# A change to a kernel

A Trainium2 kernel in Tile for eight cores. Each change is traced through the code before it is run; then its result is given, and at the end why.

## The inputs

From the reference program:

~~~python
kernel_name = 'mk_vit_tower_d1_tok_img512_r4_93eed6'
~~~

The reference program's inputs, by name, type and shape, before any split over the cores:

~~~text
x: bfloat16 [16, 3, 96, 96]
L0_tok_w: bfloat16 [128, 768]
L0_tok_b: bfloat16 [128]
L0_attn_w_q_u: bfloat16 [128, 512]
L0_attn_w_k_u: bfloat16 [128, 512]
L0_attn_w_v_u: bfloat16 [128, 512]
L0_attn_w_q_c: bfloat16 [128, 512]
L0_attn_w_k_c: bfloat16 [128, 512]
L0_attn_w_v_c: bfloat16 [128, 512]
L0_attn_w_out: bfloat16 [512, 128]
L0_ffn_Wg: bfloat16 [128, 8]
L0_ffn_W1: bfloat16 [8, 128, 512]
L0_ffn_b1: bfloat16 [8, 512]
L0_ffn_W2: bfloat16 [8, 512, 128]
L0_ffn_b2: bfloat16 [8, 128]
~~~

## The kernel

This version passes the check below.

~~~python
import concourse.bass as bass
from concourse import mybir
BF = mybir.dt.bfloat16
F32 = mybir.dt.float32
U32 = mybir.dt.uint32
ACT = mybir.ActivationFunctionType
ALU = mybir.AluOpType
AX = mybir.AxisListType
NEG = -1.0e30
EPS = 1e-5
def input_shard_spec():
    return {"x": (("core_a", "core_b", "hbm"), None, None, None)}
def kernel(tc, ins, outs):
    nc = tc.nc
    with (
        tc.sbuf_pool(name="sb", bufs=1) as sb,
        tc.psum_pool(name="ps", bufs=1) as ps,
        tc.manual_schedule(),
    ):
        _body(tc, nc, ins, outs, sb, ps)
def _body(tc, nc, ins, outs, sb, ps):
    x = ins["x"]
    out = outs[0]
    PE, DVE, AC, PL, SP = nc.tensor, nc.vector, nc.scalar, nc.gpsimd, nc.sync
    def f2(t):
        return t.rearrange("p a b -> p (a b)")
    def S(name, shape, dt=BF):
        return sb.tile(shape, dt, name=name)
    def P(name, shape, bank, dt=F32):
        return ps.tile(shape, dt, name=name, offset=bank * 2048)
    def mm(o, l, r, start, stop):
        PE.matmul(o, l, r, start=start, stop=stop, skip_group_check=True)
    w_sb = S("w_sb", [128, 784])
    x_sb = S("x_sb", [64, 12, 96])
    SP.dma_start(out=w_sb[:, 0:768], in_=ins["L0_tok_w"][:, :])
    xv = x[:, :, :, :].rearrange("b c (hp ph) w -> c b ph hp w", ph=16)
    ones1 = S("ones1", [128, 128])
    DVE.memset(ones1[:], 1.0)
    DVE.memset(x_sb[32:64].rearrange("p a b -> p (a b)").bitcast(U32), 0x3F803F80)
    def load_x(e, c, b):
        e.dma_start(out=x_sb[16 * c:16 * c + 16, 6 * b:6 * b + 6, :], in_=xv[c, b])
    load_x(AC, 0, 0)
    load_x(SP, 1, 0)
    load_x(AC, 2, 0)
    load_x(SP, 1, 1)
    load_x(AC, 2, 1)
    AC.preload_act_table_set("natural_log_exp_and_others")
    wts = {}
    for nme in ["k_u", "q_u", "v_u", "q_c", "k_c", "v_c"]:
        wts[nme] = S("w" + nme, [128, 512])
        SP.dma_start(out=wts[nme][:], in_=ins["L0_attn_w_" + nme][:, :])
    wo = S("wo", [128, 4, 128])
    SP.dma_start(out=wo[:], in_=ins["L0_attn_w_out"][:, :].rearrange("(c p) e -> p c e", p=128))
    w1 = S("w1", [128, 8, 512])
    w2 = S("w2", [128, 32, 128])
    w1v = ins["L0_ffn_W1"][:, :, :].rearrange("e d f -> d e f")
    w2v = ins["L0_ffn_W2"][:, :, :].rearrange("e (fb f) d -> f (e fb) d", f=128)
    for hlf in range(2):
        SP.dma_start(out=w1[:, 4 * hlf:4 * hlf + 4, :], in_=w1v[:, 4 * hlf:4 * hlf + 4, :])
    for hlf in range(2):
        SP.dma_start(out=w2[:, 16 * hlf:16 * hlf + 16, :], in_=w2v[:, 16 * hlf:16 * hlf + 16, :])
    ident = S("ident", [128, 128])
    cmat = S("cmat", [128, 129])
    onesm = S("onesm", [128, 128])
    zero1 = S("zero1", [128, 1])
    maskc = S("maskc", [128, 4, 36])
    masks = S("masks", [128, 4, 36])
    maska = S("maska", [128, 36])
    maskr = S("maskr", [128, 36])
    a_bd = S("a_bd", [128, 8, 128])
    p_bd = S("p_bd", [128, 8, 72])
    vT = S("vT", [128, 4, 2, 64])
    sq = S("sq", [128, 2, 64])
    b1t = S("b1t", [128, 128])
    b2t = S("b2t", [128, 128])
    two72 = S("two72", [128, 72])
    sel = S("sel", [128, 32, 144])
    epst = S("epst", [128, 1], F32)
    wg = S("wg", [128, 8])
    mhalf = S("mhalf", [72, 1], F32)
    PL.memset(mhalf[:], -0.5)
    DVE.memset(zero1[:], 0.0)
    DVE.memset(w_sb[:, 768:784], 0.0)
    DVE.memset(cmat[:, 128:129], 1.0 / 128)
    DVE.memset(epst[:], EPS)
    DVE.memset(onesm[:], 1.0 / 128)
    DVE.memset(sq[:], 0.0)
    PL.affine_select(
        out=ident[:], in_=ones1[:], pattern=[[-1, 128]], compare_op=ALU.is_equal,
        fill=0.0, base=0, channel_multiplier=1,
    )
    PL.dma_start(out=w_sb[:, 768:769], in_=ins["L0_tok_b"][:].unsqueeze(1))
    load_x(PL, 0, 1)
    DVE.tensor_scalar(cmat[:, 0:128], ident[:], 1.0 / 128, None, ALU.subtract)
    DVE.memset(a_bd[:], 0.0)
    DVE.memset(p_bd[:], 0.0)
    DVE.memset(vT[:], 0.0)
    for im in range(2):
        sl = slice(64 * im, 64 * im + 64)
        PL.affine_select(
            out=masks[sl], in_=zero1[sl].unsqueeze(1).broadcast_to([64, 4, 36]),
            pattern=[[0, 4], [-1, 36]], compare_op=ALU.is_gt, fill=NEG, base=0, channel_multiplier=1,
        )
    for im in range(2):
        sl = slice(64 * im, 64 * im + 64)
        PL.affine_select(
            out=maska[sl], in_=ones1[sl, 0:36], pattern=[[1, 36]], compare_op=ALU.is_ge,
            fill=0.0, base=0, channel_multiplier=-1,
        )
    for im in range(2):
        sl = slice(64 * im, 64 * im + 64)
        PL.affine_select(
            out=maskc[sl], in_=zero1[sl].unsqueeze(1).broadcast_to([64, 4, 36]),
            pattern=[[0, 4], [-1, 36]], compare_op=ALU.is_ge, fill=NEG, base=0, channel_multiplier=1,
        )
    PL.memset(b1t[:], 0.0)
    PL.memset(b2t[:], 0.0)
    PL.memset(two72[:], 2.0)
    PL.dma_start(out=wg[:], in_=ins["L0_ffn_Wg"][:, :])
    PL.dma_start(out=b1t[0:32, :], in_=ins["L0_ffn_b1"][:, :].rearrange("e (fb f) -> (e fb) f", f=128))
    PL.dma_start(out=b2t[0:8, :], in_=ins["L0_ffn_b2"][:, :])
    ndum = [0]
    def warm(n, bank):
        dm = P(f"dm{ndum[0]}", [128, 128], bank)
        ndum[0] += 1
        for _ in range(n):
            mm(dm[:], ones1[:], ones1[:], True, True)
    warm(20, 7)
    wT = S("wT", [64, 16, 129])
    wview = w_sb[:, :].rearrange("e (m q) -> e q m", q=16)
    qord = list(range(1, 16)) + [0]
    for g in range(6):
        qs = qord[3 * g:3 * g + 3]
        pw = P(f"pwT{g}", [64, 3, 129], g)
        for j, q in enumerate(qs):
            mm(pw[0:49, j, :], wview[:, q], cmat[:], True, True)
        dst = wT[0:49, qs[0]:qs[0] + len(qs), :]
        if g % 2 == 0:
            DVE.tensor_copy(dst, pw[0:49, 0:len(qs)])
        else:
            AC.copy(dst, pw[0:49, 0:len(qs)])
    xq = x_sb[:, :, :].rearrange("p bh (wp q) -> p q (bh wp)", q=16)
    warm(10, 7)
    hT = P("hT", [128, 72], 6)
    for i, q in enumerate(qord):
        mm(hT[:], wT[0:49, q, 0:128], xq[0:49, q], i == 0, i == 15)
    hc = S("hc", [128, 72])
    sqv = sq[:, :, 0:36]
    AC.activation(sqv, hT[:].rearrange("p (a b) -> p a b", a=2), ACT.Square)
    DVE.tensor_copy(hc[:], hT[:])
    acc = P("acc", [72, 129], 7)
    def residual(lo, hi):
        for i in range(lo, hi):
            mm(acc[:], xq[0:49, qord[i]], wT[0:49, qord[i], :], i == 0, False)
    pj = {}
    def proj(nme, bank):
        pt = P("p" + nme, [128, 4, 72], bank)
        for blk in range(4):
            mm(pt[:, blk, :], wts[nme][:, 128 * blk:128 * blk + 128], hc[:], True, True)
        pj[nme] = pt
    residual(0, 6)
    varp = P("varp", [128, 73], 4)
    mm(varp[:, 0:72], onesm[:], sqv, True, True)
    mm(varp[:, 72:73], sq[:].rearrange("p a b -> p (a b)"), onesm[:, 0:1], True, True)
    proj("k_u", 0)
    proj("q_u", 2)
    proj("v_u", 1)
    proj("q_c", 5)
    proj("k_c", 6)
    proj("v_c", 3)
    residual(6, 16)
    lnv = S("lnv", [128, 73], F32)
    rst = S("rst", [128, 73], F32)
    AC.activation(lnv[:], varp[:], ACT.Ln, bias=epst[:])
    AC.activation(rst[:], lnv[:], ACT.Exp, scale=-0.5)
    rcol = rst[:, 72:73]
    qk = {n: S("s" + n, [128, 4, 72]) for n in ["k_u", "q_u", "v_u", "q_c", "k_c"]}
    rb = rst[:, 0:72].unsqueeze(1).broadcast_to([128, 4, 72])
    DVE.tensor_scalar(qk["k_u"][:], pj["k_u"][:], 1.0 / 16, None, ALU.mult)
    DVE.tensor_tensor(qk["q_u"][:], pj["q_u"][:], rb, ALU.mult)
    AC.copy(qk["v_u"][:], pj["v_u"][:])
    AC.preload_act_table_set("exp_and_others")
    PL.tensor_scalar(maskr[:], maska[:], rcol, None, ALU.mult)
    DVE.tensor_tensor(qk["q_c"][:], pj["q_c"][:], rb, ALU.mult)
    DVE.tensor_tensor(qk["k_c"][:], pj["k_c"][:], rb, ALU.mult)
    def scores(p, hp, lname, rname, start):
        for hh in range(4):
            for im in range(2):
                mm(
                    p[64 * im:64 * im + 36, 36 * hh:36 * hh + 36],
                    qk[lname][64 * hp:64 * hp + 64, hh, 36 * im:36 * im + 36],
                    qk[rname][64 * hp:64 * hp + 64, hh, 36 * im:36 * im + 36],
                    start, True,
                )
    sg = P("sg", [128, 2, 512], 0)
    for hp in range(2):
        mm(sg[:, hp, 0:144], ident[:], f2(masks[:]), True, False)
    for hp in range(2):
        scores(sg[:, hp, :], hp, "k_u", "q_u", False)
    aps = []
    for hp, bank in ((0, 2), (1, 4)):
        a = P(f"ap{hp}", [128, 144], bank)
        scores(a, hp, "v_u", "q_c", True)
        aps.append(a)
    th = S("th", [128, 2, 4, 36])
    for hp in range(2):
        AC.activation(f2(th[:, hp]), sg[:, hp, 0:144], ACT.Tanh, scale=rcol)
    for hp in range(2):
        for im in range(2):
            sl = slice(64 * im, 64 * im + 36)
            DVE.tensor_tensor(
                a_bd[sl, 4 * hp:4 * hp + 4, 64 * im:64 * im + 36],
                aps[hp][sl].rearrange("p (b c) -> p b c", b=4),
                maskr[sl].unsqueeze(1).broadcast_to([36, 4, 36]),
                ALU.mult,
            )
    AC.copy(vT[:, :, :, 0:36], pj["v_c"][:].rearrange("p a (b c) -> p a b c", b=2))
    scp = []
    def causal(hp, bank):
        p = P(f"sc{hp}", [128, 144], bank)
        scp.append(p)
        mm(p[:], ident[:], f2(maskc[:]), True, False)
        scores(p, hp, "q_c", "k_c", False)
    causal(0, 6)
    warm(8, 3)
    sus = []
    for hp, bank in ((0, 5), (1, 4)):
        su = P(f"su{hp}", [128, 4, 36], bank)
        for hh in range(4):
            mm(su[:, hh, :], a_bd[:, 4 * hp + hh, :], ones1[:, 0:36], True, False)
            mm(su[:, hh, :], a_bd[:, 4 * hp + hh, :], th[:, hp, hh, :], False, True)
        sus.append(su)
    causal(1, 2)
    vw = S("vw", [128, 8, 128])
    vwps = []
    for hp in range(2):
        vwp = P(f"vwp{hp}", [128, 4, 128], hp)
        for hh in range(4):
            mm(
                vwp[:, hh, :],
                vT[64 * hp:64 * hp + 64, hh].rearrange("p a b -> p (a b)"),
                wo[64 * hp:64 * hp + 64, hh, :], True, True,
            )
        vwps.append(vwp)
    wgp = P("wgp", [128, 8], 3)
    mm(wgp[:], cmat[:, 0:128], wg[:], True, True)
    t2 = S("t2", [128, 2, 144], F32)
    u = S("u", [128, 2, 144], F32)
    z = S("z", [128, 2, 144], F32)
    m = S("m", [128, 2, 4], F32)
    d = S("d", [128, 2, 4, 36], F32)
    pe = S("pe", [128, 2, 4, 36])
    sm = S("sm", [128, 2, 4], F32)
    rs = S("rs", [128, 2, 4], F32)
    pn = S("pn", [128, 2, 4, 36])
    for hp in range(2):
        AC.activation(t2[:, hp], f2(sus[hp][:]), ACT.Tanh, scale=1.0 / 32)
    for hp in range(2):
        AC.activation(vw[:, 4 * hp:4 * hp + 4], vwps[hp][:], ACT.Copy, scale=rcol)
    zv = [z[:, hp].rearrange("p (h k) -> p h k", k=36) for hp in range(2)]
    for hp in range(2):
        DVE.scalar_tensor_tensor(u[:, hp], t2[:, hp], 1.0, f2(sus[hp][:]), ALU.add, ALU.mult)
    for hp in range(2):
        DVE.scalar_tensor_tensor(z[:, hp], u[:, hp], -0.25, scp[hp][:], ALU.mult, ALU.add)
    for hp in range(2):
        DVE.tensor_reduce(m[:, hp], zv[hp], AX.X, ALU.max)
    for hp in range(2):
        DVE.tensor_tensor(d[:, hp], zv[hp], m[:, hp].unsqueeze(2).broadcast_to([128, 4, 36]), ALU.subtract)
        AC.activation(pe[:, hp], d[:, hp], ACT.Exp, scale=0.125)
    wgc = S("wgc", [128, 8])
    DVE.tensor_copy(wgc[:], wgp[:])
    for hp in range(2):
        DVE.tensor_reduce(sm[:, hp], pe[:, hp], AX.X, ALU.add)
    for hp in range(2):
        DVE.reciprocal(rs[:, hp], sm[:, hp])
    for hp in range(2):
        DVE.tensor_tensor(pn[:, hp], pe[:, hp], rs[:, hp].unsqueeze(2).broadcast_to([128, 4, 36]), ALU.mult)
    PL.tensor_copy(sel[:], ident[:, 0:32].unsqueeze(2).broadcast_to([128, 32, 144]))
    warm(40, 0)
    ptps = [P(f"ptp{im}", [128, 8, 36], (3, 5)[im]) for im in range(2)]
    for hp in range(2):
        for hh in range(4):
            for im in range(2):
                mm(ptps[im][64 * im:64 * im + 36, 4 * hp + hh, :], pn[:, hp, hh, :],
                   ident[:, 64 * im:64 * im + 36], True, True)
    DVE.tensor_copy(p_bd[0:36, :, 0:36], ptps[0][0:36])
    AC.copy(p_bd[64:100, :, 36:72], ptps[1][64:100])
    AC.preload_act_table_set("gelu_and_others")
    for h in range(8):
        mm(acc[:, 0:128], p_bd[:, h, :], vw[:, h, :], False, h == 7)
    h2T = P("h2T", [128, 72], 0)
    mm(h2T[:], ident[:], hc[:], True, False)
    for h in range(8):
        mm(h2T[:], vw[:, h, :], p_bd[:, h, :], False, h == 7)
    groups = [(1, 1, 3), (2, 2, 3), (4, 2, 3), (6, 1, 3), (0, 2, 3), (2, 2, 3), (4, 1, 2)]
    b0s = [sum(nb * per for _, nb, per in groups[:i]) for i in range(len(groups))]
    fps = {}
    def bias(gi):
        bank, nb, per = groups[gi]
        fps[gi] = P(f"f{gi}", [128, nb, 512], bank)
        for k in range(nb):
            s0 = b0s[gi] + k * per
            mm(fps[gi][:, k, 0:144 * per], b1t[:], f2(sel[:, s0:s0 + per, :]), True, False)
    st6 = S("st6", [72, 6], F32)
    mv = S("mv", [72, 2], F32)
    rs2 = S("rs2", [72, 1], F32)
    h2s = S("h2s", [72, 128])
    mcol = S("mcol", [72, 1], F32)
    h2Ts = S("h2Ts", [128, 72])
    vare = S("vare", [72, 1], F32)
    mx8 = S("mx8", [72, 8], F32)
    dl = S("dl", [72, 1], F32)
    tr = S("tr", [72, 1], F32)
    ih = S("ih", [72, 72])
    ihn = S("ihn", [72, 72])
    dg = S("dg", [72, 2, 72])
    xT = S("xT", [128, 144])
    DVE.bn_stats(st6[:], acc[:, 0:128])
    DVE.bn_aggr(mv[:], st6[:])
    DVE.tensor_scalar(vare[:], mv[:, 1:2], EPS, None, ALU.add)
    PL.tensor_tensor(rs2[:], vare[:], mhalf[:], ALU.pow)
    DVE.tensor_copy(h2Ts[:], h2T[:])
    bias(0)
    lg = P("lg", [72, 8], 0)
    mm(lg[:], h2Ts[:], wgc[:], True, True)
    DVE.tensor_scalar(h2s[:], acc[:, 0:128], mv[:, 0:1], None, ALU.subtract)
    DVE.max(mx8[:], lg[:])
    DVE.scalar_tensor_tensor(dl[:], mx8[:, 0:1], mx8[:, 1:2], rs2[:], ALU.subtract, ALU.mult)
    AC.activation(tr[:], dl[:], ACT.Tanh, scale=0.5)
    DVE.tensor_scalar(ih[:], ident[0:72, 0:72], rs2[:], 0.5, ALU.mult, ALU.mult)
    DVE.tensor_scalar(ihn[:], ident[0:72, 0:72], rs2[:], -0.5, ALU.mult, ALU.mult)
    bias(1)
    bias(2)
    bias(3)
    DVE.scalar_tensor_tensor(dg[:, 0, :], ih[:], tr[:], ih[:], ALU.mult, ALU.add)
    DVE.scalar_tensor_tensor(dg[:, 1, :], ihn[:], tr[:], ih[:], ALU.mult, ALU.add)
    xTp = P("xTp", [128, 144], 0)
    mm(xTp[:], h2s[:], f2(dg[:]), True, True)
    DVE.tensor_copy(xT[:], xTp[:])
    DVE.tensor_copy(mcol[:], acc[:, 128:129])
    def ffn1(gi):
        bank, nb, per = groups[gi]
        for j in range(nb * per):
            blk = b0s[gi] + j
            mm(fps[gi][:, j // per, 144 * (j % per):144 * (j % per) + 144],
               w1[:, blk // 4, 128 * (blk % 4):128 * (blk % 4) + 128], xT[:], False, True)
    def gelu(gi):
        bank, nb, per = groups[gi]
        n = nb * per
        g = S(f"g{gi}", [128, n, 144])
        AC.activation(g[:].rearrange("p (a b) c -> p a (b c)", a=nb), fps[gi][:, :, 0:144 * per], ACT.Gelu)
        gs = S(f"gs{gi}", [128, n, 72])
        DVE.tensor_tensor(gs[:], g[:, :, 0:72], g[:, :, 72:144], ALU.add)
        return gs
    def ffn2(gi, gs):
        bank, nb, per = groups[gi]
        for j in range(nb * per):
            blk = b0s[gi] + j
            mm(acc[:, 0:128], gs[:, j, :], w2[:, blk, :], False, blk == 31)
    for gi in range(4):
        ffn1(gi)
    gss = [gelu(gi) for gi in range(4)]
    mm(acc[:, 0:128], two72[:], b2t[:], False, False)
    ffn2(0, gss[0])
    for gi in range(4, 7):
        bias(gi)
        ffn1(gi)
        gss.append(gelu(gi))
        if gi < 6:
            ffn2(gi - 3, gss[gi - 3])
    for gi in range(3, 7):
        ffn2(gi, gss[gi])
    ob = S("ob", [72, 128])
    DVE.tensor_scalar(ob[:], acc[:, 0:128], mcol[:], None, ALU.add)
    every = S("every", [72, 8, 128])
    with tc.collective(replica_groups=[list(range(8))], shared_outs=[every[:]], sems=1) as cc:
        (recv,) = cc.sems
        inc = cc.remote_dma_broadcast_einops(every[:], ob[:], remote_sem=recv, repeat="R p f -> S p R f")
        cc.wait_inc(recv, inc, acquire=[every[:]])
    SP.dma_start(out=out[:, :, :].flatten().rearrange("(r p f) -> p r f", r=8, p=72), in_=every[:])
~~~

## The check

Each version is built for the chip and then run in the instruction-level simulator with its race detector on. The run must end, and the outputs must be finite and agree with the reference within bounds. A version can fail by a data race, a semaphore race, a deadlock, NaN or inf, wrong values, a read of memory that it has not written, or a refusal by the build. The simulator fills memory that was never written with NaN and refuses most reads of bytes that still belong to an earlier tile. Tile gives a tile its slot at its first write; tiles of one tag take their slots in the order in which the code first writes them, while other ready work may be reordered; a deadlock over slots is found when the kernel is built.

## Change 1, to the kernel above

~~~diff
--- before.py
+++ after.py
@@ -8,6 +8,8 @@
 AX = mybir.AxisListType
 NEG = -1.0e30
 EPS = 1e-5
+EPS_HI = 0.0179443359375
+EPS_LO = -5.5789947509765625e-05
 def input_shard_spec():
     return {"x": (("core_a", "core_b", "hbm"), None, None, None)}
 def kernel(tc, ins, outs):
@@ -92,6 +94,12 @@
     PL.dma_start(out=w_sb[:, 768:769], in_=ins["L0_tok_b"][:].unsqueeze(1))
     load_x(PL, 0, 1)
     DVE.tensor_scalar(cmat[:, 0:128], ident[:], 1.0 / 128, None, ALU.subtract)
+    mrs = S("mrs", [128, 72])
+    epsr = S("epsr", [128, 1])
+    DVE.memset(mrs[:], 0.0)
+    DVE.memset(epsr[:], 0.0)
+    DVE.memset(epsr[0:1], EPS_HI)
+    DVE.memset(epsr[32:33], EPS_LO)
     DVE.memset(a_bd[:], 0.0)
     DVE.memset(p_bd[:], 0.0)
     DVE.memset(vT[:], 0.0)
@@ -128,9 +136,11 @@
     warm(20, 7)
     wT = S("wT", [64, 16, 129])
     wview = w_sb[:, :].rearrange("e (m q) -> e q m", q=16)
-    qord = list(range(1, 16)) + [0]
-    for g in range(6):
-        qs = qord[3 * g:3 * g + 3]
+    qord = list(range(2, 16)) + [0, 1]
+    g0 = 0
+    for g, gn in enumerate([3, 3, 3, 3, 2, 2]):
+        qs = qord[g0:g0 + gn]
+        g0 += gn
         pw = P(f"pwT{g}", [64, 3, 129], g)
         for j, q in enumerate(qs):
             mm(pw[0:49, j, :], wview[:, q], cmat[:], True, True)
@@ -140,7 +150,6 @@
         else:
             AC.copy(dst, pw[0:49, 0:len(qs)])
     xq = x_sb[:, :, :].rearrange("p bh (wp q) -> p q (bh wp)", q=16)
-    warm(10, 7)
     hT = P("hT", [128, 72], 6)
     for i, q in enumerate(qord):
         mm(hT[:], wT[0:49, q, 0:128], xq[0:49, q], i == 0, i == 15)
@@ -148,17 +157,15 @@
     sqv = sq[:, :, 0:36]
     AC.activation(sqv, hT[:].rearrange("p (a b) -> p a b", a=2), ACT.Square)
     DVE.tensor_copy(hc[:], hT[:])
-    acc = P("acc", [72, 129], 7)
-    def residual(lo, hi):
-        for i in range(lo, hi):
-            mm(acc[:], xq[0:49, qord[i]], wT[0:49, qord[i], :], i == 0, False)
+    hlo = S("hlo", [128, 72])
+    DVE.tensor_tensor(hlo[:], hT[:], hc[:], ALU.subtract)
+    warm(7, 7)
     pj = {}
     def proj(nme, bank):
         pt = P("p" + nme, [128, 4, 72], bank)
         for blk in range(4):
             mm(pt[:, blk, :], wts[nme][:, 128 * blk:128 * blk + 128], hc[:], True, True)
         pj[nme] = pt
-    residual(0, 6)
     varp = P("varp", [128, 73], 4)
     mm(varp[:, 0:72], onesm[:], sqv, True, True)
     mm(varp[:, 72:73], sq[:].rearrange("p a b -> p (a b)"), onesm[:, 0:1], True, True)
@@ -168,7 +175,10 @@
     proj("q_c", 5)
     proj("k_c", 6)
     proj("v_c", 3)
-    residual(6, 16)
+    mrow = P("mrow", [1, 72], 7)
+    for i, q in enumerate(qord):
+        mm(mrow[:], wT[0:49, q, 128:129], xq[0:49, q], i == 0, i == 15)
+    warm(8, 4)
     lnv = S("lnv", [128, 73], F32)
     rst = S("rst", [128, 73], F32)
     AC.activation(lnv[:], varp[:], ACT.Ln, bias=epst[:])
@@ -181,7 +191,9 @@
     AC.copy(qk["v_u"][:], pj["v_u"][:])
     AC.preload_act_table_set("exp_and_others")
     PL.tensor_scalar(maskr[:], maska[:], rcol, None, ALU.mult)
+    PL.tensor_copy(sel[:], ident[:, 0:32].unsqueeze(2).broadcast_to([128, 32, 144]))
     DVE.tensor_tensor(qk["q_c"][:], pj["q_c"][:], rb, ALU.mult)
+    DVE.tensor_copy(mrs[0:1], mrow[:])
     DVE.tensor_tensor(qk["k_c"][:], pj["k_c"][:], rb, ALU.mult)
     def scores(p, hp, lname, rname, start):
         for hh in range(4):
@@ -214,6 +226,10 @@
                 maskr[sl].unsqueeze(1).broadcast_to([36, 4, 36]),
                 ALU.mult,
             )
+    wos = S("wos", [128, 4], F32)
+    womn = S("womn", [128, 4])
+    DVE.tensor_reduce(wos[:], wo[:], AX.X, ALU.add)
+    DVE.tensor_scalar(womn[:], wos[:], -1.0 / 128, None, ALU.mult)
     AC.copy(vT[:, :, :, 0:36], pj["v_c"][:].rearrange("p a (b c) -> p a b c", b=2))
     scp = []
     def causal(hp, bank):
@@ -236,14 +252,19 @@
     for hp in range(2):
         vwp = P(f"vwp{hp}", [128, 4, 128], hp)
         for hh in range(4):
+            vh = vT[64 * hp:64 * hp + 64, hh].rearrange("p a b -> p (a b)")
+            mm(vwp[:, hh, :], vh, wo[64 * hp:64 * hp + 64, hh, :], True, False)
+            mm(vwp[:, hh, :], vh, womn[64 * hp:64 * hp + 64, hh:hh + 1].broadcast_to([64, 128]), False, True)
+        vwps.append(vwp)
+    wgp = P("wgp", [128, 16], 3)
+    mm(wgp[:, 0:8], cmat[:, 0:128], wg[:], True, True)
+    for hp in range(2):
+        for hh in range(4):
             mm(
-                vwp[:, hh, :],
+                wgp[:, 8 + 4 * hp + hh:9 + 4 * hp + hh],
                 vT[64 * hp:64 * hp + 64, hh].rearrange("p a b -> p (a b)"),
-                wo[64 * hp:64 * hp + 64, hh, :], True, True,
+                womn[64 * hp:64 * hp + 64, hh:hh + 1], True, True,
             )
-        vwps.append(vwp)
-    wgp = P("wgp", [128, 8], 3)
-    mm(wgp[:], cmat[:, 0:128], wg[:], True, True)
     t2 = S("t2", [128, 2, 144], F32)
     u = S("u", [128, 2, 144], F32)
     z = S("z", [128, 2, 144], F32)
@@ -268,15 +289,20 @@
         DVE.tensor_tensor(d[:, hp], zv[hp], m[:, hp].unsqueeze(2).broadcast_to([128, 4, 36]), ALU.subtract)
         AC.activation(pe[:, hp], d[:, hp], ACT.Exp, scale=0.125)
     wgc = S("wgc", [128, 8])
-    DVE.tensor_copy(wgc[:], wgp[:])
+    DVE.tensor_copy(wgc[:], wgp[:, 0:8])
+    vwm = S("vwm", [128, 8])
+    DVE.tensor_scalar(vwm[:], wgp[:, 8:16], rcol, -1.0, ALU.mult, ALU.mult)
     for hp in range(2):
         DVE.tensor_reduce(sm[:, hp], pe[:, hp], AX.X, ALU.add)
     for hp in range(2):
         DVE.reciprocal(rs[:, hp], sm[:, hp])
     for hp in range(2):
         DVE.tensor_tensor(pn[:, hp], pe[:, hp], rs[:, hp].unsqueeze(2).broadcast_to([128, 4, 36]), ALU.mult)
-    PL.tensor_copy(sel[:], ident[:, 0:32].unsqueeze(2).broadcast_to([128, 32, 144]))
-    warm(40, 0)
+    warm(36, 5)
+    acc = P("acc", [72, 129], 7)
+    mm(acc[:, 0:128], hc[:], ident[:], True, False)
+    mm(acc[:, 0:128], hlo[:], ident[:], False, False)
+    mm(acc[:, 128:129], two72[:], epsr[:], True, True)
     ptps = [P(f"ptp{im}", [128, 8, 36], (3, 5)[im]) for im in range(2)]
     for hp in range(2):
         for hh in range(4):
@@ -301,29 +327,25 @@
         for k in range(nb):
             s0 = b0s[gi] + k * per
             mm(fps[gi][:, k, 0:144 * per], b1t[:], f2(sel[:, s0:s0 + per, :]), True, False)
-    st6 = S("st6", [72, 6], F32)
-    mv = S("mv", [72, 2], F32)
+    ss = S("ss", [72, 1], F32)
+    sq2 = S("sq2", [72, 129])
     rs2 = S("rs2", [72, 1], F32)
     h2s = S("h2s", [72, 128])
-    mcol = S("mcol", [72, 1], F32)
     h2Ts = S("h2Ts", [128, 72])
-    vare = S("vare", [72, 1], F32)
     mx8 = S("mx8", [72, 8], F32)
     dl = S("dl", [72, 1], F32)
     tr = S("tr", [72, 1], F32)
     ih = S("ih", [72, 72])
     ihn = S("ihn", [72, 72])
     dg = S("dg", [72, 2, 72])
-    xT = S("xT", [128, 144])
-    DVE.bn_stats(st6[:], acc[:, 0:128])
-    DVE.bn_aggr(mv[:], st6[:])
-    DVE.tensor_scalar(vare[:], mv[:, 1:2], EPS, None, ALU.add)
-    PL.tensor_tensor(rs2[:], vare[:], mhalf[:], ALU.pow)
+    xT = S("xT", [128, 2, 72])
+    AC.activation(sq2[:], acc[:], ACT.Square, scale=128 ** -0.5, accum_out=ss[:])
+    PL.tensor_tensor(rs2[:], ss[:], mhalf[:], ALU.pow)
     DVE.tensor_copy(h2Ts[:], h2T[:])
+    DVE.tensor_copy(h2s[:], acc[:, 0:128])
     bias(0)
     lg = P("lg", [72, 8], 0)
     mm(lg[:], h2Ts[:], wgc[:], True, True)
-    DVE.tensor_scalar(h2s[:], acc[:, 0:128], mv[:, 0:1], None, ALU.subtract)
     DVE.max(mx8[:], lg[:])
     DVE.scalar_tensor_tensor(dl[:], mx8[:, 0:1], mx8[:, 1:2], rs2[:], ALU.subtract, ALU.mult)
     AC.activation(tr[:], dl[:], ACT.Tanh, scale=0.5)
@@ -331,19 +353,23 @@
     DVE.tensor_scalar(ihn[:], ident[0:72, 0:72], rs2[:], -0.5, ALU.mult, ALU.mult)
     bias(1)
     bias(2)
-    bias(3)
+    for h in range(8):
+        mm(acc[:, 0:128], p_bd[:, h, :], vwm[:, h:h + 1].broadcast_to([128, 128]), False, False)
+    mm(acc[:, 0:128], mrs[:], ones1[:], False, False)
+    mm(acc[:, 0:128], two72[:], b2t[:], False, False)
     DVE.scalar_tensor_tensor(dg[:, 0, :], ih[:], tr[:], ih[:], ALU.mult, ALU.add)
     DVE.scalar_tensor_tensor(dg[:, 1, :], ihn[:], tr[:], ih[:], ALU.mult, ALU.add)
-    xTp = P("xTp", [128, 144], 0)
-    mm(xTp[:], h2s[:], f2(dg[:]), True, True)
-    DVE.tensor_copy(xT[:], xTp[:])
-    DVE.tensor_copy(mcol[:], acc[:, 128:129])
+    xTps = [P(f"xTp{i}", [128, 72], (0, 6)[i]) for i in range(2)]
+    for i in range(2):
+        mm(xTps[i][:], h2s[:], dg[:, i], True, True)
+    AC.copy(xT[:, 0], xTps[0][:])
+    DVE.tensor_copy(xT[:, 1], xTps[1][:])
     def ffn1(gi):
         bank, nb, per = groups[gi]
         for j in range(nb * per):
             blk = b0s[gi] + j
             mm(fps[gi][:, j // per, 144 * (j % per):144 * (j % per) + 144],
-               w1[:, blk // 4, 128 * (blk % 4):128 * (blk % 4) + 128], xT[:], False, True)
+               w1[:, blk // 4, 128 * (blk % 4):128 * (blk % 4) + 128], f2(xT[:]), False, True)
     def gelu(gi):
         bank, nb, per = groups[gi]
         n = nb * per
@@ -358,9 +384,10 @@
             blk = b0s[gi] + j
             mm(acc[:, 0:128], gs[:, j, :], w2[:, blk, :], False, blk == 31)
     for gi in range(4):
+        if gi == 3:
+            bias(3)
         ffn1(gi)
     gss = [gelu(gi) for gi in range(4)]
-    mm(acc[:, 0:128], two72[:], b2t[:], False, False)
     ffn2(0, gss[0])
     for gi in range(4, 7):
         bias(gi)
@@ -371,7 +398,7 @@
     for gi in range(3, 7):
         ffn2(gi, gss[gi])
     ob = S("ob", [72, 128])
-    DVE.tensor_scalar(ob[:], acc[:, 0:128], mcol[:], None, ALU.add)
+    DVE.tensor_copy(ob[:], acc[:, 0:128])
     every = S("every", [72, 8, 128])
     with tc.collective(replica_groups=[list(range(8))], shared_outs=[every[:]], sems=1) as cc:
         (recv,) = cc.sems
~~~

### Trace

1. Hunks in order.
- Two constants, EPS_HI and EPS_LO.
- New SBUF tiles `mrs` [128,72] and `epsr` [128,1], with DVE memsets.
- `qord` becomes 2..15,0,1, in groups 3,3,3,3,2,2. `warm(10, 7)` goes.
- The `residual` matmuls into bank 7 go. `hlo` and `warm(7, 7)` come.
- `mrow` [1,72] goes in bank 7, and `warm(8, 4)` goes before `lnv`.
- The `sel` copy moves earlier. `mrs[0:1]` gets `mrow`.
- `wos` and `womn` are built from `wo`; `vwp` becomes two matmuls per head; `wgp` grows to 16 columns; `vwm` is added.
- `warm(36, 5)` replaces `warm(40, 0)`. `acc` (bank 7) is now first written here by three matmuls.
- bn_stats is replaced by a Square with `accum_out`; `h2s` becomes a plain copy.
- The mean terms and b2 are added into `acc`; `xT` is split over banks 0 and 6; `bias(3)` moves.
- `ob` becomes a copy.

2. Constants. `two72` is 2.0, and rows 0 and 32 of `epsr` hold the two parts, the rest 0. So `acc[:, 128]` = 2 × (0.0179443359 − 0.0000557899) = 0.0357771. Squared and divided by 128 this is 0.00128/128 = 1e-5, which is EPS. Start partitions 0 and 32 are quadrant starts. The arithmetic is right.

3. `qord` order. Slices of `qord`: 2-4, 5-7, 8-10, 11-13, 14-15, 0-1. Each is contiguous, so `wT[0:49, qs[0]:qs[0] + len(qs), :]` is right for every trip, the last being `wT[0:49, 0:2]`. All 16 entries are covered, and `hT` starts at i=0 and stops at i=15. The order of a sum does not alter its meaning.

4. `hlo`: `DVE.tensor_tensor(hlo[:], hT[:], hc[:], ALU.subtract)` takes one PSUM input and one SBUF input, within the limit of one PSUM tensor. `hT` in bank 6 is next taken by `proj("k_c", 6)`, written after this read in the code. Legal.

5. Bank 4. Does `warm(8, 4)` destroy `varp`? `varp` is at bank 4, and its reader `AC.activation(lnv[:], varp[:], ACT.Ln, bias=epst[:])` comes after the warm in the code. The dm tile's first write needs the slot, which `varp` gives back only once all its accessors have run. PE would therefore hold at the warm until `lnv`. `lnv` needs only the earlier `varp` matmuls and `epst`, so no cycle of instructions arises across the queues. What is left is whether manual scheduling lets ACT advance past a PE instruction that awaits a slot; the printed lines do not decide it. A build-time deadlock remains a possibility, not a finding.

6. Bank 7. `warm(7, 7)`, then `mrow`, then `acc`. `mrow` is read by `DVE.tensor_copy(mrs[0:1], mrow[:])`, placed well before the first `acc` write, so the slot change is orderly. The remaining rows of `mrs` were zeroed, and the product with `ones1` adds the row mean to all 128 columns.

7. Centering. `womn` is −(row sum)/128 of `wo`, so `vwp` = v·wo + v·womn is centered; each pair runs start then add, one head after another. A later start in the same bank comes only after the earlier head's pair is complete, and clearing bits leaves its data. `wgp[:, 8:16]` gets single matmuls, all with start and none accumulating. `vwm` multiplies by rcol and −1, giving the mean back. The zero-step broadcast moving operands stay inside dim 1. `DVE.tensor_scalar(vwm...)` reads PSUM and one pointer scalar, which is legal.

8. `sel` move: it reads `ident`, made at the start on PL; `bias` reads it later. `warm(36, 5)` takes bank 5 after `sus[0]`, whose readers `t2` and `u` precede it in the code.

9. `acc`. The lines are:
`mm(acc[:, 0:128], hc[:], ident[:], True, False)`
`mm(acc[:, 0:128], hlo[:], ident[:], False, False)`
`mm(acc[:, 128:129], two72[:], epsr[:], True, True)`
Does the third spoil the first two? By the Trainium skill's PSUM page, a matmul with first_mm clears the written-bits over the whole 2 KiB bank on each 32-partition quadrant the output touches, whichever columns it writes. The output has 72 partitions, so quadrants 0, 1 and 2 are touched, which is all of `acc`. After it, columns 0..127 hold hc + hlo as data with clear bits, and only column 128 has its bit set.

10. Next write to columns 0..127: `mm(acc[:, 0:128], p_bd[:, h, :], vw[:, h, :], False, h == 7)` at h=0. Its start is False and the bits are clear, so it overwrites rather than adds. hc + hlo is gone, and only head 0's product stands. h=1..7 then add, since h=0 set the bits. `acc[:, 0:128]` ends as the attention sum without the residual. PE runs these matmuls in program order, so no schedule puts the eps matmul before the hc one. Nothing in between sets the bits again: the `ptps` matmuls go to banks 3 and 5.

11. How far does it travel? `sq2`, `ss` and `rs2` are computed from the wrong `acc`; `h2s` copies it. `h2T` in bank 0 still adds `hc` through its own start, so the logits see the right row but the wrong scale. Finally `DVE.tensor_copy(ob[:], acc[:, 0:128])` outputs attention plus FFN plus row mean, without the centered token embedding. The loss is a full residual term, not a rounding.

12. Could NaN come of it? `ss` includes EPS, so the pow input is positive. All values stay finite.

13. Remaining places. `AC.activation(sq2[:], acc[:], ...)` reads all 129 columns, all written. The later adds to `acc` must follow the reads by `sq2` and `h2s`, an order given by the tile's dependences. `xTps` at banks 0 and 6: `lg` is read by `DVE.max` and `sc0` by `z` before these writes; `bias(3)` at bank 6 now follows the `xT` copies in the code. `xT` [128,2,72] flattens to 144 columns. `b2t` with `two72` is still added once. These hold.

14. Weighing. The cleared bits in bank 7 are certain on every schedule, raise no error and drop the residual from the output. The early warm in bank 4 is a lesser chance of a refusal or deadlock at build. The forecast is that the run will end with finite numbers that disagree with the reference.

Verdict before the run: it gives wrong values (chance of passing: 10 in 100).

### Result

The version failed with a data race.

~~~text
concourse.bass_interp.WorkerRaceCondition: Worker process crashed during simulation: 1 (exit code 1), 2 (exit code 1), 3 (exit code 1), 4 (exit code 1), 5 (exit code 1), 6 (exit code 1), 7 (exit code 1), 8 (exit code 1)
Worker 1 raised bass_rust.PsumBankConflict: PSUM bank conflict (core 0): PE WRITE(wgp_465) and the earlier PE WRITE(wgp_465) both use PSUM bank 3, partitions 0-31, and nothing orders them: the earlier instruction is PE instruction #412 and engine PE is only synchronized with PE instructions through #320. PSUM collision: two Tensor Engine matmuls from different row tiles (stationary operands at SBUF partitions 0 and 64, tiling mode 64x128) write the same PSUM bank quadrant (partitions 0-127 and 0-127) without ordering. The PE array runs different row tiles of one tiling mode concurrently; on tr [cut]
Prior Instruction I-470 :  PE Matmult out=[dt.float32@wgp_465_set+11:[[16, 128], [1, 1]]] in=[dt.bfloat16@womn_395_set+3:[[4, 64], [1, 1]], dt.bfloat16@vT_144_set+384:[[512, 64], [1, 128]]] start_tensor_calc=True stop_tensor_calc=True tile_size=(64, 128) tile_position=(0, 0) ldweights=False  layer=timed_kernel
Current Instruction I-471 :  PE Matmult out=[dt.float32@wgp_465_set+12:[[16, 128], [1, 1]]] in=[dt.bfloat16@womn_395_set+256:[[4, 64], [1, 1]], dt.bfloat16@vT_144_set+32768:[[512, 64], [1, 128]]] start_tensor_calc=True stop_tensor_calc=True tile_size=(64, 128) tile_position=(64, 0) ldweights=False  layer=timed_kernel
Prior Instruction Traceback:
File "kernel.py", line 22, in kernel
_body(tc, nc, ins, outs, sb, ps)
File "kernel.py", line 263, in _body
mm(
File "kernel.py", line 34, in mm
PE.matmul(o, l, r, start=start, stop=stop, skip_group_check=True)
~~~

## Trying a fix

Worker 1 (core 0) reports I-470 and I-471, both unordered PE writes to `wgp` in bank 3. They are the new loop's step from `hp` 0, `hh` 3 (column 11, stationary `vT` at partition 0) to `hp` 1, `hh` 0 (column 12, partition 64). Tiling mode 64x128 lets both row tiles write all quadrants of one bank, and Tile adds only queue order. The change's 16-column `wgp` set this off. The `hp` 1 columns need another bank; bank 7 is free between `mrow` and `acc`, while banks 0 to 6 are in use. `vwp` and `scores` already split `hp` by bank. Step 9's separate fault is mended too: the epsilon matmul starts last in `acc` and clears the hc + hlo bits, so it must go first.

~~~diff
--- before.py
+++ after.py
@@ -257,10 +257,11 @@
             mm(vwp[:, hh, :], vh, womn[64 * hp:64 * hp + 64, hh:hh + 1].broadcast_to([64, 128]), False, True)
         vwps.append(vwp)
-    wgp = P("wgp", [128, 16], 3)
+    wgp = P("wgp", [128, 12], 3)
+    wgq = P("wgq", [128, 4], 7)
     mm(wgp[:, 0:8], cmat[:, 0:128], wg[:], True, True)
     for hp in range(2):
         for hh in range(4):
             mm(
-                wgp[:, 8 + 4 * hp + hh:9 + 4 * hp + hh],
+                (wgp[:, 8 + hh:9 + hh], wgq[:, hh:hh + 1])[hp],
                 vT[64 * hp:64 * hp + 64, hh].rearrange("p a b -> p (a b)"),
                 womn[64 * hp:64 * hp + 64, hh:hh + 1], True, True,
@@ -292,5 +293,6 @@
     DVE.tensor_copy(wgc[:], wgp[:, 0:8])
     vwm = S("vwm", [128, 8])
-    DVE.tensor_scalar(vwm[:], wgp[:, 8:16], rcol, -1.0, ALU.mult, ALU.mult)
+    DVE.tensor_scalar(vwm[:, 0:4], wgp[:, 8:12], rcol, -1.0, ALU.mult, ALU.mult)
+    DVE.tensor_scalar(vwm[:, 4:8], wgq[:], rcol, -1.0, ALU.mult, ALU.mult)
     for hp in range(2):
         DVE.tensor_reduce(sm[:, hp], pe[:, hp], AX.X, ALU.add)
@@ -301,7 +303,7 @@
     warm(36, 5)
     acc = P("acc", [72, 129], 7)
+    mm(acc[:, 128:129], two72[:], epsr[:], True, True)
     mm(acc[:, 0:128], hc[:], ident[:], True, False)
     mm(acc[:, 0:128], hlo[:], ident[:], False, False)
-    mm(acc[:, 128:129], two72[:], epsr[:], True, True)
     ptps = [P(f"ptp{im}", [128, 8, 36], (3, 5)[im]) for im in range(2)]
     for hp in range(2):
~~~

Row tile 0 now writes bank 3 and row tile 64 writes bank 7. `mrow` is read before `wgq` takes bank 7, and `acc` waits for the new `vwm` read, which precedes `pn` on DVE, so no circular wait appears. Column 128 keeps its data when the hc matmul clears bits, and nothing adds to it later. The remaining risk is a hidden race or value fault after PE instruction 412, since the simulation stopped there. Chance of passing: 80 in 100.

The patched version passed the check.

The run confirms that the version with both repairs ends without a race and agrees with the reference; it was not run on a chip. It cures the bank fault, keeps every term of the change, and gives up some freedom: the first write of `acc` now waits for the `vwm` read of `wgq`. The two repairs ran together, so neither is proven alone, and the version with only the bank repaired was not run.

## Why change 1 failed

By the Trainium skill's PSUM page, two TensorE writes from different row tiles may not access one bank at the same time, and software must order them; queue order does not. Before the change, `wgp` had a single matmul over all 128 partitions.

On a chip the sums could come out wrong. The page reports silently wrong sums at 1-2 fp32 columns for such writes, and these outputs are one column wide.

The trace in hindsight. Step 7 went wrong. It closed the new columns with "`wgp[:, 8:16]` gets single matmuls, all with start and none accumulating". That settles only the written-bits. It passed the columns without looking at the start partitions of `vT[64 * hp:64 * hp + 64, hh]` and `womn[64 * hp:64 * hp + 64, hh:hh + 1]`.

The fault of steps 9 and 10 follows from the code and the PSUM page, but no run showed it: the race stopped the first simulation, and the patched version has the `epsr` matmul ahead of the `hc` one. Step 14 ranked this fault first and forecast that the run would end, which was false: the bank conflict, which no step considered, comes earlier in the program. The deadlock left open in step 5 did not occur: the failing version was built and simulated.

To carry over. When a change adds matmuls whose operands start at different partitions among 0, 32, 64 and 96, so that they run on different row tiles of one tiling mode, check that no two row tiles write the same PSUM bank and quadrant unless a wait or an explicit drain orders them; disjoint columns and PE queue order do not separate them.
